# A change to a kernel

A Trainium2 kernel in raw Bass. Each change is traced through the code before it is run; then its result is given, and at the end why.

## The inputs

From the reference program:

~~~python
kernel_name = 'mk_metaformer_d1_conv_nchw128_r4_de9199'
_drawn_inputs = setup_inputs
def setup_inputs(seed: int=0):
    np.random.seed(seed)
    _w = jnp.asarray
    def _rec_inputs():
        import jax
        import jax.numpy as jnp
        _gk = jax.random.key(seed)
        x = -7.109e-05 + 0.9999 * jax.random.normal(jax.random.fold_in(_gk, 1), (8, 32, 64, 64), jnp.float32)
        return x
    x = _rec_inputs()
    def _L0_conv_setup():
        import jax, jax.numpy as jnp
        import numpy as np
        HEADS = 4
        DIM_HEAD = 32
        LN_EPS = 1e-05
        key = jax.random.key(seed)
        k1, k2, k3 = jax.random.split(key, 3)
        B, C, T, F = (8, 32, 64, 64)
        hidden = HEADS * DIM_HEAD
        x = jax.random.normal(k1, (B, C, T, F), dtype=jnp.float32)
        w_qkv = jax.random.normal(k2, (hidden * 3, C), dtype=jnp.float32) * (1.0 / np.sqrt(C))
        b_qkv = jnp.zeros((hidden * 3,), dtype=jnp.float32)
        w_out = jax.random.normal(k3, (C, hidden), dtype=jnp.float32) * (1.0 / np.sqrt(hidden))
        b_out = jnp.zeros((C,), dtype=jnp.float32)
        g_ln = jnp.ones((C,), dtype=jnp.float32)
        return {'x': x, 'w_qkv': w_qkv, 'b_qkv': b_qkv, 'w_out': w_out, 'b_out': b_out, 'g_ln': g_ln}
    _L0_conv_all = _L0_conv_setup()
    _L0_conv_in = {k: v for k, v in _L0_conv_all.items() if k in ('w_qkv', 'b_qkv', 'w_out', 'b_out', 'g_ln')}
    del _L0_conv_all
    def _L0_ffn_setup():
        import jax, jax.numpy as jnp
        import numpy as np
        B, N, D, C, E, K = (8, 2048, 32, 32, 8, 2)
        key = jax.random.key(seed)
        k0, k1, k2 = jax.random.split(key, 3)
        x = jax.random.normal(k0, (B, N, D), dtype=jnp.float32)
        router_w = jax.random.normal(k1, (D, E), dtype=jnp.float32) * 0.05
        router_b = jnp.zeros((E,), dtype=jnp.float32)
        expert_w = jax.random.normal(k2, (E, D, C), dtype=jnp.float32) * (1.0 / np.sqrt(D))
        expert_b = jnp.zeros((E, C), dtype=jnp.float32)
        return {'x': x, 'router_w': router_w, 'router_b': router_b, 'expert_w': expert_w, 'expert_b': expert_b}
    _L0_ffn_all = _L0_ffn_setup()
    _L0_ffn_in = {k: v for k, v in _L0_ffn_all.items() if k in ('router_w', 'router_b', 'expert_w', 'expert_b')}
    del _L0_ffn_all
    return {'x': x, 'L0_conv_w_qkv': _L0_conv_in['w_qkv'], 'L0_conv_b_qkv': _L0_conv_in['b_qkv'], 'L0_conv_w_out': _L0_conv_in['w_out'], 'L0_conv_b_out': _L0_conv_in['b_out'], 'L0_conv_g_ln': _L0_conv_in['g_ln'], 'L0_ffn_router_w': _L0_ffn_in['router_w'], 'L0_ffn_router_b': _L0_ffn_in['router_b'], 'L0_ffn_expert_w': _L0_ffn_in['expert_w'], 'L0_ffn_expert_b': _L0_ffn_in['expert_b']}
def setup_inputs(seed=0):
    import zlib
    import numpy as np
    out = dict(_drawn_inputs(seed))
    spreads = {'L0_conv_b_qkv': (0.0, 2.0),
     'L0_conv_b_out': (0.0, 0.1),
     'L0_conv_g_ln': (1.0, 0.2),
     'L0_ffn_router_b': (0.0, 0.1),
     'L0_ffn_expert_b': (0.0, 0.1)}
    factors = {'L0_conv_w_qkv': 8.0, 'L0_conv_w_out': 8.0}
    for name, (base, spread) in spreads.items():
        noise = np.random.default_rng([zlib.crc32(name.encode()), seed]).standard_normal(out[name].shape)
        drawn = base * np.exp(spread * noise) if base else spread * noise
        out[name] = jnp.asarray(drawn.astype(out[name].dtype))
    for name, factor in factors.items():
        out[name] = (out[name] * factor).astype(out[name].dtype)
    return out
~~~

## The kernel

This version passes the check below. Parts that the changes do not touch are left out, as marked.

~~~python
import concourse.bass as bass
from concourse import mybir
from contextlib import ExitStack
NB, C, N = 8, 32, 4096
HEADS, DH = 4, 32
CH = HEADS * DH
P = 128
G = N // P
J = P // C
T = G // J
E = 8
EPS = 1e-5
EPS_IN = 1e-6
# ... lines 14 to 19 stand in the diff
    ALU, ACT, AX = mybir.AluOpType, mybir.ActivationFunctionType, mybir.AxisListType
    x_v = x.rearrange("b c (j t) f -> b j c (t f)", j=J)
    out_v = out.rearrange("b c (j t) f -> b j c (t f)", j=J)
    ctx = ExitStack()
    with ctx:
        def sb(name, shape, dt=f32):
            return ctx.enter_context(nc.sbuf_tensor(name, shape, dt))
        def sem(name):
            return ctx.enter_context(nc.semaphore(name))
# ... lines 29 to 37 left out
        g_rep = sb("g_rep", [P, C])
        u_mean = sb("u_mean", [C + 1, HEADS])
        maxpick = sb("maxpick", [P, 16, CH], f16)
# ... lines 41 to 60 left out
        wscale = sb("wscale", [P, 3])
        winv = sb("winv", [P, 3])
        ws_q = w_stack[:, 0:CH]
        ws_k = w_stack[:, CH:2 * CH]
        ws_e = w_stack[:, 2 * CH:2 * CH + E * C]
        ws_r = w_stack[:, 2 * CH + E * C:NW]
        x_in = sb("x_in", [P, N // J])
        x_tok = sb("x_tok", [P, 2, G * C])
        LN = (1, 2, 3)
        centered = {k: sb(f"centered{k}", [P, G * C]) for k in LN}
# ... lines 71 to 78 left out
        rstd = {k: sb(f"rstd{k}", [P, G]) for k in LN}
        xhat = sb("xhat", [P, G, C + 1])
        xhat3 = sb("xhat3", [P, G, C])
        parts = {k: sb(f"parts{k}", [P, G, P], f16) for k in (1, 3)}
        stack = {k: sb(f"stack{k}", [P, N], f16) for k in (1, 3)}
# ... lines 84 to 87 left out
        ek = sb("ek", [P, 2, 4, CH])
        gnat = sb("gnat", [P, P])
        grec = sb("grec", [P, 1])
        gtr = sb("gtr", [C + 1, P])
        mix = sb("mix", [P, P])
# ... lines 93 to 95 left out
        qmax_tr = sb("qmax_tr", [P, 2, P], f16)
        eq = sb("eq", [P, 2, 4 * P])
        zrec = sb("zrec", [P, 2, 4, HEADS])
        heads = sb("heads", [P, G, CH])
        pairs = sb("pairs", [P, G, 2 * C])
        scaled = sb("scaled", [P, G * C])
        gained = sb("gained", [P, G * C])
        x2 = sb("x2", [P, G * C])
        logit = sb("logit", [P, G, E])
# ... lines 105 to 109 left out
        gates = sb("gates", [P, G, E])
# ... lines 111 to 114 left out
        gap = sb("gap", [P, G])
        e2 = sb("e2", [P, G])
        den = sb("den", [P, G])
        g1 = sb("g1", [P, G])
        g2 = sb("g2", [P, G])
        gated = sb("gated", [P, 2, E, 4, C])
# ... lines 121 to 127 stand in the diff
        setup_v = sem("setup_vector_steps")
        setup_t = sem("setup_tensor_steps")
        x_loaded = sem("x_loaded")
        stored = sem("stored")
        wide_full, wide_free = sem("wide_full"), sem("wide_free")
        narrow_full, narrow_free = sem("narrow_full"), sem("narrow_free")
        small_full, small_free = sem("small_full"), sem("small_free")
        ctx_free = sem("ctx_free")
        mean_ready = {k: sem(f"mean_ready{k}") for k in (1, 3)}
        center_ready = {k: sem(f"center_ready{k}") for k in LN}
        square_ready = {k: sem(f"square_ready{k}") for k in LN}
        rstd_ready = {k: sem(f"rstd_ready{k}") for k in LN}
        xhat_ready = {k: sem(f"xhat_ready{k}") for k in LN}
        parts_ready = {k: sem(f"parts_ready{k}") for k in (1, 3)}
        kmax_nat_ready = sem("kmax_nat_ready")
        ek_used = sem("ek_used")
        mixz_ready = sem("mixz_ready")
        qmax_nat_ready = sem("qmax_nat_ready")
# ... lines 146 to 156 stand in the diff
            def inc(self, ins):
                ins.then_inc(self.s, 1)
                self.n += 1
                return self
# ... lines 161 to 201 stand in the diff
            eng.wait_ge(free, at - slots + 1)
        block = ctx.enter_context(nc.Block())
        @block.sync
        def _(sp):
            def load(b):
                sp.dma_start(x_in[:, :], x_v[bass.ds(b, 1)].rearrange("b j c i -> (b j) c i")).then_inc(x_loaded, 16)
            load(0)
            sp.dma_start(w_nat[:, :, :], w_qkv.rearrange("(s p) c -> p s c", p=P)).then_inc(loaded, 16)
# ... lines 210 to 225 left out
            def store(b):
                sp.wait_ge(y_ready, OUTU * b + OUTU)
                sp.dma_start(out_v[bass.ds(b, 1)].rearrange("b j c i -> (b j) c i"), y_out[:, :]).then_inc(stored, 16)
                sp.wait_ge(stored, 16 * b + 16)
                sp.sem_inc(y_free, 1)
            def load_next(b):
                sp.wait_ge(mean_ready[1], b)
                load(b)
# ... lines 234 to 242 stand in the diff
        def _(pool):
            nc.gpsimd.memset(w_rows[:], 0.0).then_inc(made, 1)
            nc.gpsimd.memset(ones[:], 1.0).then_inc(made, 1)
            nc.gpsimd.memset(maxpick[:], 0.0).then_inc(made, 1)
            nc.gpsimd.memset(qk_nat[:], 0.0).then_inc(made, 1)
            nc.gpsimd.memset(kmax_nat[:], 0.0).then_inc(made, 1)
            nc.gpsimd.memset(gnat[:], 0.0).then_inc(made, 1)
            nc.gpsimd.memset(xhat[:, :, C:C + 1], 1.0).then_inc(made, 1)
# ... lines 251 to 285 left out
            def per_tile(stat):
                return stat[:].unsqueeze(2).broadcast_to([P, G, C])
            def tiles(flat):
                return flat.rearrange("p (g c) -> p g c", c=C)
            def center(k, src, b):
                pool.wait_ge(mean_ready[k], b + 1)
                nc.gpsimd.tensor_tensor(tiles(centered[k][:]), tiles(src), per_tile(nmean[k]),
                                        ALU.add).then_inc(center_ready[k], 1)
# ... lines 294 to 384 stand in the diff
            st = Chain(dve, setup_v, 0)
            dve.wait_ge(loaded, 16 * 15)
            dve.wait_ge(made, 21)
            for r in range(3):
                st.inc(nc.vector.tensor_copy(qk_nat[:, :, C * r:C * r + C], w_nat[:, 0:2, :]))
            for r in (96, 97):
                st.inc(nc.vector.tensor_copy(qk_nat[:, :, r:r + 1], b_nat[:, 0:2].unsqueeze(2)))
# ... lines 392 to 445 left out
            def tiles(flat):
                return flat.rearrange("p (g c) -> p g c", c=C)
            def over_experts(stat):
                return stat[:].unsqueeze(2).broadcast_to([P, G, E])
            def mean(k, c, src):
                c.inc(nc.vector.tensor_reduce(nsum[k][:], tiles(src), AX.X, ALU.add, negate=True))
                c.wait()
                nc.vector.tensor_scalar(nmean[k][:], nsum[k][:], 1.0 / C, None, ALU.mult).then_inc(mean_ready[k], 1)
            def inverse_root(k, c, b, eps):
# ... lines 455 to 472 left out
            def split(k, c, b, src):
                dve.wait_ge(xhat_ready[k], b + 1)
                c.inc(nc.vector.tensor_copy(parts[k][:, :, 0:C], src))
                nc.vector.tensor_copy(parts[k][:, :, 2 * C:3 * C], src).then_inc(parts_ready[k], 1)
                c.wait()
                nc.vector.tensor_tensor(parts[k][:, :, C:2 * C], src, parts[k][:, :, 0:C],
                                        ALU.subtract).then_inc(parts_ready[k], 1)
            def query_max(pos, c, g):
                for u in range(QMAX):
                    dve.wait_ge(wide_full, pos.w + pos.qmax + u + 1)
                    half = u // 2
                    nc.vector.tensor_reduce(nqmax[:, half, 32 * (u % 2):32 * (u % 2) + 32],
                                            wide[:, (pos.qmax + u) % 2, :].rearrange("p (a d) -> p a d", d=DH),
                                            AX.X, ALU.max, negate=True).then_inc(wide_free, 1)
                    if u % 2:
                        dve.wait_ge(wide_free, pos.w + pos.qmax + u + 1)
                        c.inc(nc.vector.tensor_copy(qmax_nat[:, half, 0, :], nqmax[:, half, :]))
# ... lines 490 to 503 stand in the diff
                        heads[:, 4 * u:4 * u + 4, :].rearrange("p t (h c) -> p t h c", h=HEADS),
                        src[:, :, 0:P].rearrange("p t (h c) -> p t h c", h=HEADS),
                        zrec[:, u % 2, :, :].unsqueeze(3).broadcast_to([P, 4, HEADS, C]),
                        ALU.mult).then_inc(wide_free, 1)
            def key_max(pos, c):
                for u in range(KMAX):
                    dve.wait_ge(wide_full, pos.w + pos.kmax + u + 1)
                    nc.vector.tensor_reduce(kmax[:, u:u + 1], wide[:, (pos.kmax + u) % 2, :], AX.X,
                                            ALU.max).then_inc(wide_free, 1)
                dve.wait_ge(wide_free, pos.w + pos.kmax + KMAX)
                c.inc(nc.vector.tensor_reduce(nkmax[:], kmax[:], AX.X, ALU.max, negate=True))
                c.wait()
                c.inc(nc.vector.tensor_copy(kmax_nat[:, 98:99], nkmax[:]))
# ... lines 517 to 530 stand in the diff
                nc.vector.tensor_tensor(mix[:], small[:, 0:P], ctxscale[:].rearrange("p h c -> p (h c)"),
                                        ALU.mult).then_inc(small_free, 1)
                dve.wait_ge(small_free, pos.s + pos.mix + 1)
                nc.vector.tensor_tensor(mixz[:, 0:P], mix[:], ctxbias[:].rearrange("p h c -> p (h c)"),
                                        ALU.add).then_inc(mixz_ready, 1)
            def route(pos, c):
                dve.wait_ge(small_full, pos.s + pos.logit + 1)
                nc.vector.tensor_copy(logit[:].rearrange("p g e -> p (g e)"), small[:, 0:G * E]).then_inc(small_free, 1)
                dve.wait_ge(small_free, pos.s + pos.logit + 1)
                def step(ins):
# ... lines 541 to 556 left out
            def make_gates(c, h):
                def step(ins):
                    c.inc(ins)
                    c.wait()
                dve.wait_ge(e2_ready, h + 1)
                step(nc.vector.tensor_scalar(den[:], e2[:], 1.0, None, ALU.add))
                step(nc.vector.reciprocal(g1[:], den[:]))
                step(nc.vector.tensor_scalar(g1[:], g1[:], wscale[:, 1:2], None, ALU.mult))
                step(nc.vector.tensor_tensor(g2[:], g1[:], e2[:], ALU.mult))
# ... lines 566 to 615 stand in the diff
            def mm(dst, lhs, rhs, start=True, stop=True):
                return nc.tensor.matmul(dst, lhs, rhs, start=start, stop=stop)
            def tr(dst, src, idt, start=True, stop=True):
                return nc.tensor.matmul(dst, src, idt, is_transpose=True, start=start, stop=stop)
# ... lines 620 to 631 left out
            def to_tokens(pos, f):
                pe.wait_ge(x_loaded, 16 * f + 16)
                for u in range(XT):
                    wait_slot(pe, narrow_free, pos.n + pos.xt + u, 2)
                    for t in range(4):
                        ins = tr(narrow[:, (pos.xt + u) % 2, P * t:P * t + P],
                                 x_in[:, 512 * u + P * t:512 * u + P * t + P], ident[:])
                    ins.then_inc(narrow_full, 1)
            def query_logits_by_token(pos):
                for u in range(QMAX):
                    wait_slot(pe, wide_free, pos.w + pos.qmax + u, 2)
                    for t in range(8):
                        tile = P * (8 * u + t)
                        ins = mm(wide[:, (pos.qmax + u) % 2, P * t:P * t + P], stack[1][:, tile:tile + P], ws_q)
                    ins.then_inc(wide_full, 1)
            def query_max_rows(pos, g):
                for half in range(2):
                    pe.wait_ge(qmax_nat_ready, 2 * g + half + 1)
                    wait_slot(pe, small_free, pos.s + pos.qtr + half, 1)
# ... lines 651 to 677 stand in the diff
                    wait_slot(pe, narrow_free, pos.n + off + u, 2)
                    for t in range(8):
                        ins = tr(narrow[:, (off + u) % 2, P // 2 * t:P // 2 * t + P // 2].bitcast(f16),
                                 parts[k][:, 8 * u + t, :], ident16[:])
                    ins.then_inc(narrow_full, 1)
            def key_logits_by_channel(pos):
                for u in range(KMAX):
                    pe.wait_ge(narrow_free, pos.n + pos.stack1 + u + 1)
                    wait_slot(pe, wide_free, pos.w + pos.kmax + u, 2)
                    for h in range(2):
                        at = 1024 * u + 512 * h
                        ins = mm(wide[:, (pos.kmax + u) % 2, 512 * h:512 * h + 512], ws_k, stack[1][:, at:at + 512])
                    ins.then_inc(wide_full, 1)
# ... lines 691 to 705 stand in the diff
                    for t in range(4):
                        tile = P * (4 * u + t)
                        ins = mm(narrow[:, (pos.kexp + u) % 2, P * t:P * t + P], stack[1][:, tile:tile + P], ws_kmax[:])
                    ins.then_inc(narrow_full, 1)
                    if u:
                        sum_context(pos, u - 1)
                sum_context(pos, KEXP - 1)
                pe.wait_ge(ctx_free, f + 1)
                wait_slot(pe, small_free, pos.s + pos.gtr, 1)
                tr(small[:, 0:P], gnat[:, :], ident[:]).then_inc(small_full, 1)
                pe.wait_ge(small_free, pos.s + pos.gtr + 1)
                mm(small[:, 0:P], gtr[:, :], u_mat[:, :]).then_inc(small_full, 1)
            def router(pos):
                pe.wait_ge(narrow_free, pos.n + pos.stack3 + STACK)
                wait_slot(pe, small_free, pos.s + pos.logit, 1)
# ... lines 721 to 766 stand in the diff
def kernel(**inputs):
    import numpy as _np
    import concourse.bacc as _bacc
# ... lines 770 to 781 left out
~~~

## The check

Each version is built for the chip and then run in the instruction-level simulator with its race detector on. The run must end, and the outputs must be finite and agree with the reference within bounds. A version can fail by a data race, a semaphore race, a deadlock, NaN or inf, wrong values, a read of memory that it has not written, or a refusal by the build. The simulator fills memory that was never written with NaN and refuses most reads of bytes that still belong to an earlier tile.

## Change 1, to the kernel above

~~~diff
--- before.py
+++ after.py
@@ -14,6 +14,9 @@
 SCALE = DH ** -0.5
 QMAX, NORM, KMAX, GATE = 4, 8, 4, 8
 QEXP, XT, STACK, KEXP, OUTU = 8, 2, 4, 8, 2
+STEPS = range(QEXP + 4)
+LAG = 4
+AT_STACK3, AT_ROUTE = 2, 3
 SETUP_V = 34
 def build(nc, x, w_qkv, b_qkv, w_out, b_out, g_ln, router_w, router_b, expert_w, expert_b, out):
     f32, f16, u32, i32 = mybir.dt.float32, mybir.dt.float16, mybir.dt.uint32, mybir.dt.int32
@@ -121,7 +124,7 @@
         y_out = sb("y_out", [P, N // J])
         wide = ctx.enter_context(nc.psum_tensor("wide", [P, 2, 1024], f32))
         narrow = ctx.enter_context(nc.psum_tensor("narrow", [P, 2, 512], f32))
-        ctxsum = ctx.enter_context(nc.psum_tensor("ctxsum", [P, 512], f32))
+        sums = ctx.enter_context(nc.psum_tensor("sums", [P, 512], f32))
         small = ctx.enter_context(nc.psum_tensor("small", [P, 512], f32))
         loaded = sem("weights_loaded")
         made = sem("constants_made")
@@ -146,11 +149,13 @@
         x2_ready = sem("x2_ready")
         gap_ready, e2_ready = sem("gap_ready"), sem("e2_ready")
         gated_used = sem("gated_used")
+        out_full = sem("out_full")
         y_ready = sem("y_ready")
         y_free = sem("y_free")
-        front_v, mid_v, tail_v = sem("front_vector_steps"), sem("middle_vector_steps"), sem("tail_vector_steps")
-        mid_p = sem("middle_pool_steps")
-        FRONT_V, MID_V, TAIL_V = 16, 34, 18
+        ln1_v, kq_v = sem("layernorm1_vector_steps"), sem("key_query_vector_steps")
+        ln23_v, route_v = sem("layernorm23_vector_steps"), sem("route_vector_steps")
+        heads_p, ln2_p = sem("heads_pool_steps"), sem("layernorm2_pool_steps")
+        LN1_V, KQ_V, LN23_V, ROUTE_V = 13, 13, 24, 18
         class Chain:
             def __init__(self, eng, s, base):
                 self.eng, self.s, self.base, self.n = eng, s, base, 0
@@ -161,41 +166,39 @@
             def wait(self):
                 self.eng.wait_ge(self.s, self.base + self.n)
         class Places:
-            def __init__(self, i, front, mid, tail):
+            def __init__(self, i, cur, prev, nxt):
                 if isinstance(i, int):
-                    a, b, c = min(i, NB), min(max(i - 1, 0), NB), max(i - 2, 0)
-                    self.w, self.n, self.s = 4 * a + 12 * b + 8 * c, 14 * a + 8 * b + 6 * c, 3 * a + 2 * b + c
+                    a, b, c = max(min(i + 1, NB), 0), max(min(i, NB), 0), max(i - 1, 0)
+                    self.w, self.n, self.s = 16 * b + 8 * c, 2 * a + 20 * b + 4 * c, 5 * b + c
                 else:
-                    self.w, self.n, self.s = 24 * i - 28, 28 * i - 20, 6 * i - 4
+                    self.w, self.n, self.s = 24 * i - 8, 26 * i - 2, 6 * i - 1
                 w = n = s = 0
-                if front:
-                    self.xt, n = n, n + XT
-                if mid:
-                    self.qmax, w = w, w + QMAX
-                    self.qtr, s = s, s + 2
-                if tail:
-                    self.stack3, n = n, n + STACK
-                    self.logit, s = s, s + 1
-                if mid:
-                    self.qexp, n = n, n + QEXP
-                    self.norm, w = w, w + NORM
-                if tail:
-                    self.gate, w = w, w + GATE
-                    self.out, n = n, n + OUTU
-                if front:
+                if cur:
                     self.stack1, n = n, n + STACK
                     self.kmax, w = w, w + KMAX
-                    self.ktr, s = s, s + 1
+                    self.qmax, w = w, w + QMAX
+                    self.ktr, self.qtr, self.gtr, self.mix, s = 0, 1, 3, 4, 5
                     self.kexp, n = n, n + KEXP
-                    self.gtr, s = s, s + 1
-                    self.mix, s = s, s + 1
+                if nxt:
+                    self.xt, n = n, n + XT
+                self.logit = s
+                self.qexp, self.norm, self.gate = {}, {}, {}
+                for step in STEPS:
+                    if prev and step == AT_STACK3:
+                        self.stack3, n = n, n + STACK
+                    if cur and step < QEXP:
+                        self.qexp[step], n = n, n + 1
+                    if cur and 0 <= step - 1 < NORM:
+                        self.norm[step - 1], w = w, w + 1
+                    if prev and 0 <= step - LAG < GATE:
+                        self.gate[step - LAG], w = w, w + 1
         def run(engine, iteration):
-            iteration(0, True, False, False)
-            iteration(1, True, True, False)
-            with engine.Fori(2, NB) as i:
+            iteration(-1, False, False, True)
+            iteration(0, True, False, True)
+            with engine.Fori(1, NB - 1) as i:
                 iteration(i, True, True, True)
-            iteration(NB, False, True, True)
-            iteration(NB + 1, False, False, True)
+            iteration(NB - 1, True, True, False)
+            iteration(NB, False, True, False)
         def wait_slot(eng, free, at, slots):
             if isinstance(at, int) and at < slots:
                 return
@@ -234,9 +237,9 @@
             sp.sem_inc(y_free, 1)
             load_next(1)
             load_next(2)
-            with sp.Fori(2, NB - 1) as i:
-                load_next(i + 1)
-                store(i - 2)
+            with sp.Fori(1, NB - 2) as i:
+                load_next(i + 2)
+                store(i - 1)
             for b in range(NB - 3, NB):
                 store(b)
         @block.gpsimd
@@ -294,91 +297,100 @@
             def scale(k, dst, b):
                 pool.wait_ge(rstd_ready[k], b + 1)
                 return nc.gpsimd.tensor_tensor(dst, tiles(centered[k][:]), per_tile(rstd[k]), ALU.mult)
-            def iteration(i, front, mid, tail):
-                f, g, pos = i, i - 1, Places(i, front, mid, tail)
-                if front:
-                    pool.wait_ge(narrow_free, pos.n + pos.xt + XT)
-                    center(1, x_tok[:, f % 2, :], f)
-                    if mid:
-                        pool.wait_ge(ek_used, KEXP * f)
-                    scale(1, xhat[:, :, 0:C], f).then_inc(xhat_ready[1], 1)
-                if mid:
-                    c = Chain(pool, mid_p, 3 * g)
-                    pool.wait_ge(wide_free, pos.w + pos.norm + NORM)
-                    c.inc(nc.gpsimd.tensor_tensor(pairs[:], heads[:, :, 0:2 * C], heads[:, :, 2 * C:4 * C], ALU.add))
+            def sum_heads(pos, c, f, q):
+                pool.wait_ge(wide_free, pos.w + pos.norm[2 * q + 1] + 1)
+                here = slice(8 * q, 8 * q + 8)
+                c.inc(nc.gpsimd.tensor_tensor(pairs[:, here, :], heads[:, here, 0:2 * C], heads[:, here, 2 * C:4 * C],
+                                              ALU.add))
+                c.wait()
+                c.inc(nc.gpsimd.tensor_tensor(tiles(centered[2][:])[:, here, :], pairs[:, here, 0:C],
+                                              pairs[:, here, C:2 * C], ALU.add))
+                c.wait()
+                nc.gpsimd.tensor_tensor(tiles(gained[:])[:, here, :], tiles(centered[2][:])[:, here, :],
+                                        g_rep[:].unsqueeze(1).broadcast_to([P, 8, C]),
+                                        ALU.mult).then_inc(center_ready[2], 1)
+            def iteration(i, cur, prev, nxt):
+                f, g, n, pos = i, i - 1, i + 1, Places(i, cur, prev, nxt)
+                if prev:
+                    c = Chain(pool, ln2_p, g)
+                    pool.wait_ge(rstd_ready[2], g + 1)
+                    c.inc(nc.gpsimd.tensor_tensor(tiles(scaled[:]), tiles(gained[:]), per_tile(rstd[2]), ALU.mult))
                     c.wait()
-                    nc.gpsimd.tensor_tensor(tiles(centered[2][:]), pairs[:, :, 0:C], pairs[:, :, C:2 * C],
-                                            ALU.add).then_inc(center_ready[2], 1)
-                    c.inc(scale(2, tiles(scaled[:]), g))
-                    c.wait()
-                    c.inc(nc.gpsimd.tensor_tensor(tiles(gained[:]), tiles(scaled[:]),
-                                                  g_rep[:].unsqueeze(1).broadcast_to([P, G, C]), ALU.mult))
-                    c.wait()
-                    if tail:
-                        pool.wait_ge(narrow_full, pos.n + pos.out + OUTU)
-                    nc.gpsimd.tensor_tensor(x2[:], gained[:], x_tok[:, g % 2, :], ALU.add).then_inc(x2_ready, 1)
+                    nc.gpsimd.tensor_tensor(x2[:], scaled[:], x_tok[:, g % 2, :], ALU.add).then_inc(x2_ready, 1)
                     pool.wait_ge(x2_ready, g + 1)
                     center(3, x2[:], g)
                     scale(3, xhat3[:], g).then_inc(xhat_ready[3], 1)
+                if nxt:
+                    center(1, x_tok[:, n % 2, :], n)
+                c = Chain(pool, heads_p, 8 * f)
+                if cur:
+                    sum_heads(pos, c, f, 0)
+                    sum_heads(pos, c, f, 1)
+                if nxt:
+                    if cur:
+                        pool.wait_ge(ek_used, KEXP * f + KEXP)
+                    scale(1, xhat[:, :, 0:C], n).then_inc(xhat_ready[1], 1)
+                if cur:
+                    sum_heads(pos, c, f, 2)
+                    sum_heads(pos, c, f, 3)
             run(pool, iteration)
         @block.scalar
         def _(act):
             act.wait_ge(setup_v, SETUP_V)
             def square(k, b):
-                act.wait_ge(center_ready[k], b + 1)
+                act.wait_ge(center_ready[k], 4 * b + 4 if k == 2 else b + 1)
                 nc.scalar.activation(squares[k][:], centered[k][:], ACT.Square).then_inc(square_ready[k], 1)
             def copy_stack(k, pos, off):
                 for u in range(STACK):
                     act.wait_ge(narrow_full, pos.n + off + u + 1)
                     nc.scalar.copy(stack[k][:, 1024 * u:1024 * u + 1024],
                                    narrow[:, (off + u) % 2, :].bitcast(f16)).then_inc(narrow_free, 1)
-            def key_exp(pos, f, units, front_only):
+            def key_exp(pos, f, units):
                 for u in units:
                     act.wait_ge(narrow_full, pos.n + pos.kexp + u + 1)
-                    if not (front_only and u < 2):
+                    if not (isinstance(f, int) and KEXP * f + u < 2):
                         act.wait_ge(ek_used, KEXP * f + u - 1)
                     nc.scalar.activation(ek[:, u % 2, :, :].rearrange("p a b -> p (a b)"),
                                          narrow[:, (pos.kexp + u) % 2, :], ACT.Exp,
                                          scale=wscale[:, 0:1]).then_inc(narrow_free, 1)
-            def iteration(i, front, mid, tail):
-                f, g, h, pos = i, i - 1, i - 2, Places(i, front, mid, tail)
-                if front:
+            def iteration(i, cur, prev, nxt):
+                f, g, n, pos = i, i - 1, i + 1, Places(i, cur, prev, nxt)
+                if prev:
+                    square(2, g)
+                if cur:
+                    copy_stack(1, pos, pos.stack1)
+                    key_exp(pos, f, range(0, 6))
+                if prev:
+                    square(3, g)
+                if cur:
+                    key_exp(pos, f, range(6, KEXP))
+                if nxt:
                     for u in range(XT):
                         act.wait_ge(narrow_full, pos.n + pos.xt + u + 1)
-                        nc.scalar.copy(x_tok[:, f % 2, 512 * u:512 * u + 512],
+                        nc.scalar.copy(x_tok[:, n % 2, 512 * u:512 * u + 512],
                                        narrow[:, (pos.xt + u) % 2, :]).then_inc(narrow_free, 1)
-                if tail:
-                    copy_stack(3, pos, pos.stack3)
-                if front:
-                    square(1, f)
-                if mid:
-                    for u in range(QEXP):
-                        act.wait_ge(narrow_full, pos.n + pos.qexp + u + 1)
+                for step in STEPS:
+                    if prev and step == AT_STACK3:
+                        copy_stack(3, pos, pos.stack3)
+                    if cur and step < QEXP:
+                        u = step
+                        act.wait_ge(narrow_full, pos.n + pos.qexp[u] + 1)
                         if u >= 2:
-                            act.wait_ge(wide_full, pos.w + pos.norm + u - 1)
-                        nc.scalar.activation(eq[:, u % 2, :], narrow[:, (pos.qexp + u) % 2, :], ACT.Exp,
+                            act.wait_ge(wide_full, pos.w + pos.norm[u - 2] + 1)
+                        nc.scalar.activation(eq[:, u % 2, :], narrow[:, pos.qexp[u] % 2, :], ACT.Exp,
                                              scale=wscale[:, 0:1]).then_inc(narrow_free, 1)
-                if tail:
-                    act.wait_ge(gap_ready, h + 1)
-                    nc.scalar.activation(e2[:], gap[:], ACT.Exp, scale=wscale[:, 2:3]).then_inc(e2_ready, 1)
-                    for u in range(OUTU):
-                        act.wait_ge(narrow_full, pos.n + pos.out + u + 1)
+                    if nxt and step == 0:
+                        square(1, n)
+                    if prev and step == LAG - 1:
+                        act.wait_ge(gap_ready, g + 1)
+                        nc.scalar.activation(e2[:], gap[:], ACT.Exp, scale=wscale[:, 2:3]).then_inc(e2_ready, 1)
+                    if prev and step - LAG - 1 in (3, 7) or prev and step == STEPS[-1]:
+                        u = (step - LAG - 1) // 4 if step < STEPS[-1] else 1
+                        act.wait_ge(out_full, OUTU * g + u + 1)
                         if u == 0:
-                            act.wait_ge(y_free, h + 1)
+                            act.wait_ge(y_free, g + 1)
                         nc.scalar.copy(y_out[:, 512 * u:512 * u + 512],
-                                       narrow[:, (pos.out + u) % 2, :]).then_inc(y_ready, 1)
-                        act.wait_ge(y_ready, OUTU * h + u + 1)
-                        act.sem_inc(narrow_free, 1)
-                if front:
-                    copy_stack(1, pos, pos.stack1)
-                if mid:
-                    square(2, g)
-                if front:
-                    key_exp(pos, f, range(0, 4), not mid)
-                if mid:
-                    square(3, g)
-                if front:
-                    key_exp(pos, f, range(4, KEXP), not mid)
+                                       sums[:, :]).then_inc(y_ready, 1)
             run(act, iteration)
         @block.vector
         def _(dve):
@@ -490,14 +502,15 @@
                         c.wait()
                         nc.vector.tensor_tensor(qmax_nat[:, half, 1, :], nqmax[:, half, :], qmax_nat[:, half, 0, :],
                                                 ALU.subtract).then_inc(qmax_nat_ready, 1)
+            def copy_query_max(pos):
                 for half in range(2):
                     dve.wait_ge(small_full, pos.s + pos.qtr + half + 1)
                     nc.vector.tensor_copy(qmax_tr[:, half, :],
                                           small[:, 0:P // 2].bitcast(f16)).then_inc(small_free, 1)
             def normalise(pos, c, units):
                 for u in units:
-                    dve.wait_ge(wide_full, pos.w + pos.norm + u + 1)
-                    src = wide[:, (pos.norm + u) % 2, :].rearrange("p (t c) -> p t c", t=4)
+                    dve.wait_ge(wide_full, pos.w + pos.norm[u] + 1)
+                    src = wide[:, pos.norm[u] % 2, :].rearrange("p (t c) -> p t c", t=4)
                     c.inc(nc.vector.reciprocal(zrec[:, u % 2, :, :], src[:, :, P:P + HEADS]))
                     c.wait()
                     nc.vector.tensor_tensor(
@@ -517,14 +530,15 @@
                 c.wait()
                 nc.vector.tensor_tensor(kmax_nat[:, 99:100], nkmax[:], kmax_nat[:, 98:99],
                                         ALU.subtract).then_inc(kmax_nat_ready, 1)
+            def weights_with_key_max(pos):
                 dve.wait_ge(small_full, pos.s + pos.ktr + 1)
                 nc.vector.tensor_tensor(ws_kmax[:], ws_k, small[:, 0:P // 2].bitcast(f16),
                                         ALU.add).then_inc(small_free, 1)
             def context(pos, c, f):
                 dve.wait_ge(ek_used, KEXP * f + KEXP)
-                c.inc(nc.vector.reciprocal(grec[:], ctxsum[:, C:C + 1]))
-                c.wait()
-                nc.vector.tensor_scalar(gnat[:, 0:C + 1], ctxsum[:, 0:C + 1], grec[:], None, ALU.mult).then_inc(ctx_free, 1)
+                c.inc(nc.vector.reciprocal(grec[:], sums[:, C:C + 1]))
+                c.wait()
+                nc.vector.tensor_scalar(gnat[:, 0:C + 1], sums[:, 0:C + 1], grec[:], None, ALU.mult).then_inc(ctx_free, 1)
                 dve.wait_ge(small_full, pos.s + pos.gtr + 1)
                 nc.vector.tensor_copy(gtr[:], small[0:C + 1, 0:P]).then_inc(small_free, 1)
                 dve.wait_ge(small_full, pos.s + pos.mix + 1)
@@ -566,50 +580,57 @@
                 step(nc.vector.tensor_tensor(one1[:], one1[:], over_experts(g1), ALU.mult))
                 step(nc.vector.tensor_tensor(one2[:], one2[:], over_experts(g2), ALU.mult))
                 step(nc.vector.tensor_tensor(gates[:], one1[:], one2[:], ALU.add))
-            def gate(pos, g):
-                for u in range(GATE):
-                    dve.wait_ge(wide_full, pos.w + pos.gate + u + 1)
-                    if u >= 2:
-                        dve.wait_ge(gated_used, GATE * g + u - 1)
-                    nc.vector.tensor_tensor(
-                        gated[:, u % 2, :, :, :].rearrange("p e t c -> p t e c"), wide[:, (pos.gate + u) % 2, :].rearrange(
-                            "p (t e c) -> p t e c", t=4, e=E),
-                        gates[:, 4 * u:4 * u + 4, :].unsqueeze(3).broadcast_to([P, 4, E, C]),
-                        ALU.mult).then_inc(wide_free, 1)
-            def iteration(i, front, mid, tail):
-                f, g, h, pos = i, i - 1, i - 2, Places(i, front, mid, tail)
-                cf, cm, ct = Chain(dve, front_v, FRONT_V * f), Chain(dve, mid_v, MID_V * g), Chain(dve, tail_v, TAIL_V * h)
-                if front:
+            def gate(pos, g, u):
+                dve.wait_ge(wide_full, pos.w + pos.gate[u] + 1)
+                if u >= 2:
+                    dve.wait_ge(gated_used, GATE * g + u - 1)
+                nc.vector.tensor_tensor(
+                    gated[:, u % 2, :, :, :].rearrange("p e t c -> p t e c"),
+                    wide[:, pos.gate[u] % 2, :].rearrange("p (t e c) -> p t e c", t=4, e=E),
+                    gates[:, 4 * u:4 * u + 4, :].unsqueeze(3).broadcast_to([P, 4, E, C]),
+                    ALU.mult).then_inc(wide_free, 1)
+            def iteration(i, cur, prev, nxt):
+                f, g, n, pos = i, i - 1, i + 1, Places(i, cur, prev, nxt)
+                c1, ckq = Chain(dve, ln1_v, LN1_V * n), Chain(dve, kq_v, KQ_V * f)
+                c23, cr = Chain(dve, ln23_v, LN23_V * g), Chain(dve, route_v, ROUTE_V * g)
+                if prev:
+                    inverse_root(2, c23, g, EPS)
+                if cur:
+                    key_max(pos, ckq)
+                    query_max(pos, ckq, f)
+                    weights_with_key_max(pos)
+                    copy_query_max(pos)
+                if prev:
+                    dve.wait_ge(x2_ready, g + 1)
+                    mean(3, c23, x2[:])
+                    inverse_root(3, c23, g, EPS)
+                if cur:
+                    context(pos, ckq, f)
+                if nxt:
                     dve.wait_ge(narrow_free, pos.n + pos.xt + XT)
-                    mean(1, cf, x_tok[:, f % 2, :])
-                if mid:
-                    query_max(pos, cm, g)
-                if front:
-                    inverse_root(1, cf, f, EPS_IN)
-                if mid:
-                    normalise(pos, cm, range(0, 2))
-                if tail:
-                    route(pos, ct)
-                if mid:
-                    normalise(pos, cm, range(2, NORM))
-                if tail:
-                    make_gates(ct, h)
-                    gate(pos, h)
-                    assert ct.n == TAIL_V, ct.n
-                if front:
-                    split(1, cf, f, xhat[:, :, 0:C])
-                    key_max(pos, cf)
-                if mid:
-                    inverse_root(2, cm, g, EPS)
-                    dve.wait_ge(x2_ready, g + 1)
-                    mean(3, cm, x2[:])
-                    inverse_root(3, cm, g, EPS)
-                if front:
-                    context(pos, cf, f)
-                    assert cf.n == FRONT_V, cf.n
-                if mid:
-                    split(3, cm, g, xhat3[:])
-                    assert cm.n == MID_V, cm.n
+                    mean(1, c1, x_tok[:, n % 2, :])
+                if prev:
+                    split(3, c23, g, xhat3[:])
+                    assert c23.n == LN23_V, c23.n
+                for step in STEPS:
+                    if cur and 0 <= step - 1 < NORM:
+                        normalise(pos, ckq, (step - 1,))
+                    if nxt and step == 2:
+                        inverse_root(1, c1, n, EPS_IN)
+                    if prev and step == AT_ROUTE:
+                        route(pos, cr)
+                    if prev and step == LAG:
+                        make_gates(cr, g)
+                    if prev and 0 <= step - LAG < GATE:
+                        gate(pos, g, step - LAG)
+                    if nxt and step == LAG + 4:
+                        split(1, c1, n, xhat[:, :, 0:C])
+                if nxt:
+                    assert c1.n == LN1_V, c1.n
+                if cur:
+                    assert ckq.n == KQ_V, ckq.n
+                if prev:
+                    assert cr.n == ROUTE_V, cr.n
             run(dve, iteration)
         @block.tensor
         def _(pe):
@@ -651,27 +672,22 @@
                     tr(small[:, 0:P // 2].bitcast(f16),
                        qmax_nat[:, half, :, :].rearrange("p a b -> p (a b)"), ident16[:]).then_inc(small_full, 1)
             def attend(pos, u):
-                pe.wait_ge(narrow_free, pos.n + pos.qexp + u + 1)
-                wait_slot(pe, wide_free, pos.w + pos.norm + u, 2)
+                pe.wait_ge(narrow_free, pos.n + pos.qexp[u] + 1)
+                wait_slot(pe, wide_free, pos.w + pos.norm[u], 2)
                 for t in range(4):
-                    ins = mm(wide[:, (pos.norm + u) % 2, 256 * t:256 * t + P + HEADS],
+                    ins = mm(wide[:, pos.norm[u] % 2, 256 * t:256 * t + P + HEADS],
                              eq[:, u % 2, P * t:P * t + P], mixz[:, :])
                 ins.then_inc(wide_full, 1)
-            def query_side(pos, g):
-                pe.wait_ge(mixz_ready, g + 1)
-                for u in range(QEXP):
-                    half = u // 4
-                    wait_slot(pe, narrow_free, pos.n + pos.qexp + u, 2)
-                    pe.wait_ge(small_free, pos.s + pos.qtr + half + 1)
-                    slot = (pos.qexp + u) % 2
-                    mm(narrow[:, slot, :], ws_q, stack[1][:, 512 * u:512 * u + 512], stop=False)
-                    for t in range(4):
-                        ins = mm(narrow[:, slot, P * t:P * t + P], maxpick[:, 4 * (u % 4) + t, :],
-                                 qmax_tr[:, half, :], start=False, stop=(t == 3))
-                    ins.then_inc(narrow_full, 1)
-                    if u:
-                        attend(pos, u - 1)
-                attend(pos, QEXP - 1)
+            def query_logits(pos, u):
+                half = u // 4
+                wait_slot(pe, narrow_free, pos.n + pos.qexp[u], 2)
+                pe.wait_ge(small_free, pos.s + pos.qtr + half + 1)
+                slot = pos.qexp[u] % 2
+                mm(narrow[:, slot, :], ws_q, stack[1][:, 512 * u:512 * u + 512], stop=False)
+                for t in range(4):
+                    ins = mm(narrow[:, slot, P * t:P * t + P], maxpick[:, 4 * (u % 4) + t, :],
+                             qmax_tr[:, half, :], start=False, stop=(t == 3))
+                ins.then_inc(narrow_full, 1)
             def make_stack(k, pos, off, b):
                 pe.wait_ge(parts_ready[k], 2 * b + 2)
                 for u in range(STACK):
@@ -691,15 +707,18 @@
             def sum_context(pos, u):
                 pe.wait_ge(narrow_free, pos.n + pos.kexp + u + 1)
                 for t in range(4):
-                    ins = mm(ctxsum[:, 0:C + 1], ek[:, u % 2, t, :], xhat[:, 4 * u + t, :],
+                    ins = mm(sums[:, 0:C + 1], ek[:, u % 2, t, :], xhat[:, 4 * u + t, :],
                              start=(u == 0 and t == 0), stop=(u == KEXP - 1 and t == 3))
                 ins.then_inc(ek_used, 1)
-            def key_side(pos, f, front_only):
+            def key_max_row(pos, f):
                 pe.wait_ge(kmax_nat_ready, f + 1)
                 wait_slot(pe, small_free, pos.s + pos.ktr, 1)
                 tr(small[:, 0:P // 2].bitcast(f16), kmax_nat[:, :], ident16[:]).then_inc(small_full, 1)
+            def key_side(pos, f, first, tail_before):
                 pe.wait_ge(small_free, pos.s + pos.ktr + 1)
-                if not front_only:
+                if tail_before:
+                    pe.wait_ge(y_ready, OUTU * (f - 1))
+                if not first:
                     pe.wait_ge(ctx_free, f)
                 for u in range(KEXP):
                     wait_slot(pe, narrow_free, pos.n + pos.kexp + u, 2)
@@ -721,46 +740,52 @@
                 for t in range(G):
                     ins = mm(small[:, E * t:E * t + E], stack[3][:, P * t:P * t + P], ws_r)
                 ins.then_inc(small_full, 1)
-            def experts(pos, g):
-                for u in range(GATE + 1):
-                    if u < GATE:
-                        wait_slot(pe, wide_free, pos.w + pos.gate + u, 2)
-                        for t in range(4):
-                            tile = P * (4 * u + t)
-                            ins = mm(wide[:, (pos.gate + u) % 2, 256 * t:256 * t + 256],
-                                     stack[3][:, tile:tile + P], ws_e)
-                        ins.then_inc(wide_full, 1)
-                    if u:
-                        add_experts(pos, g, u - 1)
+            def experts(pos, u):
+                wait_slot(pe, wide_free, pos.w + pos.gate[u], 2)
+                for t in range(4):
+                    tile = P * (4 * u + t)
+                    ins = mm(wide[:, pos.gate[u] % 2, 256 * t:256 * t + 256], stack[3][:, tile:tile + P], ws_e)
+                ins.then_inc(wide_full, 1)
             def add_experts(pos, g, v):
-                pe.wait_ge(wide_free, pos.w + pos.gate + v + 1)
+                pe.wait_ge(wide_free, pos.w + pos.gate[v] + 1)
                 if v % 4 == 0:
-                    wait_slot(pe, narrow_free, pos.n + pos.out + v // 4, 2)
-                dst = narrow[:, (pos.out + v // 4) % 2, P * (v % 4):P * (v % 4) + P]
+                    if not (isinstance(g, int) and g == 0 and v == 0):
+                        pe.wait_ge(y_ready, OUTU * g + v // 4)
+                dst = sums[:, P * (v % 4):P * (v % 4) + P]
                 for e in range(E):
                     ins = tr(dst, gated[:, v % 2, e, :, :].rearrange("p t c -> p (t c)"), ident[:], start=(e == 0), stop=False)
                 ins.then_inc(gated_used, 1)
                 ins = tr(dst, x2[:, P * v:P * v + P], ident[:], start=False, stop=True)
                 if v % 4 == 3:
-                    ins.then_inc(narrow_full, 1)
-            def iteration(i, front, mid, tail):
-                f, g, h, pos = i, i - 1, i - 2, Places(i, front, mid, tail)
-                if front:
-                    to_tokens(pos, f)
-                if mid:
-                    query_logits_by_token(pos)
-                    query_max_rows(pos, g)
-                if tail:
-                    make_stack(3, pos, pos.stack3, h)
-                    router(pos)
-                if mid:
-                    query_side(pos, g)
-                if tail:
-                    experts(pos, h)
-                if front:
+                    ins.then_inc(out_full, 1)
+            def iteration(i, cur, prev, nxt):
+                f, g, n, pos = i, i - 1, i + 1, Places(i, cur, prev, nxt)
+                if cur:
                     make_stack(1, pos, pos.stack1, f)
                     key_logits_by_channel(pos)
-                    key_side(pos, f, not mid)
+                    query_logits_by_token(pos)
+                    key_max_row(pos, f)
+                    query_max_rows(pos, f)
+                    key_side(pos, f, isinstance(f, int) and f == 0, not isinstance(f, int) or f > 1)
+                if nxt:
+                    to_tokens(pos, n)
+                for step in STEPS:
+                    if prev and step == AT_STACK3:
+                        make_stack(3, pos, pos.stack3, g)
+                    if cur and step < QEXP:
+                        query_logits(pos, step)
+                    if prev and step == AT_ROUTE:
+                        router(pos)
+                    if cur and 0 <= step - 1 < NORM:
+                        if step == 1:
+                            pe.wait_ge(mixz_ready, f + 1)
+                        attend(pos, step - 1)
+                    if prev and 0 <= step - LAG < GATE:
+                        experts(pos, step - LAG)
+                    if prev and 0 <= step - LAG - 1 < GATE:
+                        add_experts(pos, g, step - LAG - 1)
+                if prev:
+                    add_experts(pos, g, GATE - 1)
             run(pe, iteration)
 _INS = ['x', 'L0_conv_w_qkv', 'L0_conv_b_qkv', 'L0_conv_w_out', 'L0_conv_b_out', 'L0_conv_g_ln',
         'L0_ffn_router_w', 'L0_ffn_router_b', 'L0_ffn_expert_w', 'L0_ffn_expert_b']
~~~

### Trace

1. The diff in order.
- Constants: `STEPS` = 0..11, `LAG` 4, `AT_STACK3` 2, `AT_ROUTE` 3.
- PSUM `ctxsum` becomes `sums`; it now also takes the expert output that used `narrow`.
- Semaphores: `out_full` is new and the chain semaphores are regrouped (13, 13, 24, 18).
- `Places` and `run`: iterations -1..NB, each with cur f=i, prev g=i-1, nxt n=i+1.
- Sync: load and store loop bounds.
- Pool: `sum_heads` in quarters; `gained` is formed before `scaled`; the wait before `x2` goes.
- Scalar: new order; `y_out` is copied from `sums`; the increment of `narrow_free` goes.
- Vector: split helpers, per-step interleave.
- Tensor: `query_logits`, `attend`, `experts`, `add_experts` per step; new waits on `y_ready`.

2. Counts in `Places`. A cur trip uses wide 4+4+8=16, narrow 4+8+8=20, small 5. A prev trip uses 8, 4, 1; a nxt trip uses narrow 2. Symbolic: w=16i+8(i-1)=24i-8, n=2(i+1)+20i+4(i-1)=26i-2, s=6i-1, all as coded. At i=0: n=2, w=0. At i=7 n=16+140+24=180; adding 24 gives 204, and i=8 yields 16+160+28=204. For w, 160+24=184=128+56; for s, 41+6=47. The w and n bases are always even, so slot parity from the relative offset holds.

3. Does each queue use slots in numbered order? Narrow on PE: stack1, kexp, xt, then per step stack3 before `query_logits(2)`; ACT consumes `copy_stack(1)`, `key_exp` 0..5 and 6..7, xt, then per step stack3 before qexp[2]. Wide on PE: kmax, qmax, then norm[step-1] before gate[step-4]; DVE the same. Small: ktr, qtr 0 and 1, gtr, mix, logit on both. All three match.

4. Chain totals. The old front total 16 = mean 1 + root + split 1 + key_max 2 + context 1 makes the root 11. New: 1+11+1=13; 2+2+1+8=13; 11+1+11+1=24; route is unchanged at 18. Pool: 2 increments times 4 quarters is `8 * f`; `ln2_p` counts one per trip. Negative bases at i=-1 are never waited on.

5. `sums` has two users. Can `add_experts(g, 0)` overwrite the context before DVE reads it? `pe.wait_ge(mixz_ready, f + 1)` at step 1 precedes `add_experts` at step 5, and `mixz_ready` follows both reads of `sums`. In the other direction, `key_side` of f waits `y_ready >= 2(f-1)`: f=2 needs 2, both copies of g=0; f=7 needs 12, through g=5. f=1 has no output yet. Between halves, v=4 waits `y_ready >= 2g+1`, so ACT's read of the bank ends before PE writes there again. The Trainium skill's PSUM page says `first_mm` clears bits, not data, so the closed column groups v=0..2 keep their values while v=3 starts.

6. ACT output steps. step-5 in (3,7) means step 8 (u=0) and step 12, which is not in the range; step 11 gives u=1. At step 11 it waits `out_full >= 2g+2`, raised by PE's v=7 after the loop. PE does not wait for ACT in between except for u=0 at v=4. Both copies are reached once.

7. The removed Pool wait: may Pool overwrite `x2` for g while PE still transposes `x2` of g-1? Pool waits `rstd_ready[2] >= g+1`, which follows ACT's `square(2, g)`; ACT issues that after the previous iteration's wait on `out_full >= 2g`, whose increment sits on the last `x2` transpose. The body of `inverse_root` is left out; its link is the `square_ready[2]` increment. The wait is thus replaced by a chain.

8. `x_tok`: n and g share a slot. ACT writes xt of n in the iteration where Pool adds `x_tok[:, g % 2, :]`. ACT first runs `square(3, g)`, waiting `center_ready[3] >= g+1`; Pool issues that center after `pool.wait_ge(x2_ready, g + 1)`. The read has ended, and the slot is free.

9. Other overwrites. `heads` of f: DVE's `inverse_root(2, g)` needs all four `center_ready[2]` of g (4g+4), hence Pool has read `heads`. `centered[2]` is complete by the `c.wait()` before the counting multiply; its rewrite follows `rstd_ready[2]`. `xhat` waits `ek_used >= 8f+8`. `parts[1]` at step 8 follows `xhat_ready[1]`, which follows `ek_used`, after `make_stack(1)` on PE; the skill's TensorE page states that MATMULs start and complete in program order. The same order covers `stack`, `eq` slots 0 and 1, `qmax_tr`, `ws_kmax`, and `gated` for u<2, since each writer waits for a PE count issued after the old reads.

10. Deadlock, start of an iteration. DVE needs `square(2)`, fed by the previous trip; then kmax and qmax, which PE issues before `key_max_row`. qtr half 0 needs ktr freed by `weights_with_key_max`, which DVE reaches after `query_max`; no cycle. ACT stops at `square(3)` after kexp 5; that needs DVE `mean(3)`, placed before `context`. `context` waits 8f+8, reached once ACT passes `square(3)`. `mean(1)` follows `context`, so PE gets gtr and mix and then runs `to_tokens`.

11. Deadlock in the steps. Step 2: PE's stack3 slots were freed by ACT qexp 0 and 1. Step 3: ACT does qexp[3], then waits `gap_ready`. DVE's `normalise` 2 needs `attend(2)`, which PE issues after the router and which needs qexp[2]. DVE then routes; ACT makes `e2`; DVE's step 4 needs `attend(3)`, with qexp[3] already freed. `experts(0)` needs norm[2] freed, done. Step 6 `gate` u=2 needs `gated_used` 8g+1 from step 5. Step 8 `split(1)` needs Pool's `scale(1)`, which needs norm[3] (step 4) and the root of step 2. Every wait points backwards.

12. Sync. Loads 1 and 2, then trips 1..5 load 3..7 and store 0..4; stores 5..7 follow. Load n waits mean n-1 from an earlier iteration, and `store(g-1)` precedes the `y_free >= g+1` need. `mean(1)` waits for xt freed, so `x_in` is no longer being read.

13. Edges. i=-1 runs only xt, center, root, split; i=8 has `logit`=0 and no qexp. PSUM stays at 4+2+1+1 banks. The new Pool operands are SBUF tiles with slices of 8 groups, legal there. `gained`, `scaled` and `centered[2]` are each written before their first read.

14. Weighing. No fault was found. The riskiest access is `x2` rewritten without its old wait, closed by ACT's `act.wait_ge(out_full, OUTU * g + u + 1)` ahead of the next `square(2, g)`; sharing `sums` comes next, closed by `mixz_ready` and `y_ready`. The multiplication order in `scaled` changes only rounding. The forecast is a pass, with residual doubt about left-out lines.

Verdict before the run: it passes the check (chance of passing: 88 in 100).

### Result

The version passed the check.

## Why change 1 passed

A near version deadlocked:

~~~text
DeadlockException: Deadlock detected!
simulate(): machine quiescent with 60 timeline(s) still parked — deadlock:
  core 0 I-158: parked on SemWait { wait: SyncWait { sync_type: semaphore, id: 113, ant_name: Some("mean_ready1"), wait_mode: sem_ge_imm, wait_value: Some(2), wait_reg: None }, receive_overhead_ns: 35 }
  core 0 I-1784: parked on SemWait { wait: SyncWait { sync_type: semaphore, id: 107, ant_name: Some("wide_free"), wait_mode: sem_ge_imm, wait_value: Some(5), wait_reg: None }, receive_overhead_ns: 29 }
[cut]
~~~

From that version to this one (the hunks that bear on the fault; 13 others are left out):

~~~diff
--- before.py
+++ after.py
@@ -601,6 +598,6 @@
                 if cur:
                     key_max(pos, ckq)
+                    query_max(pos, ckq, f)
                     weights_with_key_max(pos)
-                    query_max(pos, ckq, f)
                     copy_query_max(pos)
                 if prev:
~~~

The narrowest place is the start of a cur trip, where `wide` has two slots. PE issues `key_logits_by_channel`, then `query_logits_by_token`, and only then `key_max_row`. The vector engine must therefore free query units before it waits for the key row. The line that keeps this is `query_max(pos, ckq, f)` ahead of `weights_with_key_max(pos)`.

The near version had these two the other way round. After `key_max`, `wide_free` stood at 4 for i=0. Query unit 2 sits at 4+2=6, so `wait_slot` asks for 6-2+1=5. That is the message's `wide_free` wait with `wait_value: Some(5)`; in the printed code only PE's `query_logits_by_token` asks for this value. The vector engine would then stand at `small_full` for the row that `key_max_row` issues after the query units: a cycle. The wait for `mean_ready1` of 2 fits both `load_next(2)` in the sync queue and `center(1, ...)` for n=1 on Pool; either is a consequence, since the next `mean(1)` comes later on the stuck vector queue. The rule comes from the code's own waits and issue order.

The other new sharing, `sums`, is kept by `pe.wait_ge(ctx_free, f + 1)` in `key_side`, ahead of any `add_experts`, and by PE's waits on `y_ready`, of which the one at v=4 in `add_experts` holds the second half behind ACT's read of the first. A version without them is not run. The simulator pass settles nothing about the chip.

The trace in hindsight. Step 10 decided it: it names the order in which the vector engine reaches `weights_with_key_max` "after `query_max`". It did not count the `wide_free` of 5 that makes the order necessary.

Step 13 is false in "i=-1 runs only xt, center, root, split": that trip also runs `mean(1, ...)`, `square(1, n)` and `scale(1, ...)`. The other counts recount as given, among them bases 204, 184 and 47 and, with that 11, chain totals 13, 13 and 24; the 18 is carried over from `TAIL_V`, since its helpers are partly left out.

Steps 4 and 7 rest partly on the left-out body of `inverse_root`; step 4's 11 is inferred from the old total of 16. The pass settles the doubt about left-out lines for this run.

To carry over. When a change reorders waits among helpers on one queue, check the peer queue's issue order together with its slot count: here a wait for a row issued after four units over two slots must come after at least the first two of those units are freed, so that the peer can issue the other two.
